# A change to a kernel

A Trainium2 kernel in Tile. Each change is traced through the code before it is run; then its result is given, and at the end why.

## The inputs

The reference program's inputs, by name, type and shape:

~~~text
x: float32 [64, 256, 256]
adj: int32 [64, 256, 256]
L0_gnn_W: float32 [256, 256]
L0_gnn_a: float32 [512, 1]
L0_ffn_W_in: float32 [256, 1160]
L0_ffn_conv_w: float32 [640, 4]
L0_ffn_conv_b: float32 [640]
L0_ffn_dt_bias: float32 [8]
L0_ffn_A_log: float32 [8]
L0_ffn_D: float32 [8]
L0_ffn_norm_w: float32 [512]
L0_ffn_W_out: float32 [512, 256]
L0_ffn_W_lin: float32 [256, 256]
L0_ffn_b_lin: float32 [256]
L1_gnn_adj: float32 [1]
L1_gnn_weight: float32 [4, 256, 256]
L1_gnn_bias: float32 [256]
L1_ffn_gate_w: float32 [256, 8]
L1_ffn_gate_b: float32 [8]
L1_ffn_w1: float32 [8, 256, 1024]
L1_ffn_b1: float32 [8, 1024]
L1_ffn_w2: float32 [8, 1024, 256]
L1_ffn_b2: float32 [8, 256]
~~~

## The kernel

This version passes the check below. Parts that the changes do not touch are left out, as marked.

~~~python
import math
from contextlib import ExitStack
import concourse.bass as bass
import concourse.tile as tile
from concourse import mybir
from concourse._compat import with_exitstack
from concourse.masks import make_identity
F32 = mybir.dt.float32
I32 = mybir.dt.int32
AF = mybir.ActivationFunctionType
ALU = mybir.AluOpType
AX = mybir.AxisListType
PSUM = bass.MemoryType.PSUM
DRAM = bass.MemoryType.DRAM
P = 128
NEG_BIG = -9.0e15
FAR = float(1 << 20)
EXP_BITS = 0x7F800000
@with_exitstack
def gnn_mamba_rgcn_moe(ctx: ExitStack, tc: tile.TileContext, a: dict, out: bass.AP):
    nc = tc.nc
    x, adj = a["x"], a["adj"]
    B, N, D = x.shape
    assert N == 256 and D == 256 and B % 2 == 0
    T = B * N
    NG = B // 2
    NH = a["L0_ffn_A_log"].shape[0]
    DI = a["L0_ffn_norm_w"].shape[0]
    DPROJ = a["L0_ffn_W_in"].shape[1]
    R = a["L1_gnn_weight"].shape[0]
    E, _, F = a["L1_ffn_w1"].shape
    NCT = DI // P
    NFT = F // P
    CAP = max(1, math.ceil(1.25 * T / E))
    ST = -(-CAP // P)
    CAPP = ST * P
    NS = E * ST
    EPS = 1e-5
    def row(ap):
        return ap.rearrange("(o d) -> o d", o=1)
    ctx.enter_context(nc.allow_non_contiguous_dma("small parameter vectors"))
    const = ctx.enter_context(tc.tile_pool(name="const", bufs=1))
    dram = ctx.enter_context(tc.tile_pool(name="dram", bufs=1, space=DRAM))
    x3d = dram.tile([T, D], F32, name="x3d")
    ident = const.tile([P, P], F32, name="ident")
    make_identity(nc, ident)
    tri = const.tile([P, 3, P], F32, name="tri")
    nc.gpsimd.memset(tri, 1.0)
    for blk in (0, 2):
        nc.gpsimd.affine_select(
            out=tri[:, blk, :], in_=tri[:, blk, :], compare_op=ALU.is_ge, fill=0.0,
            base=0, pattern=[[1, P]], channel_multiplier=-1,
        )
    trif = tri.rearrange("p k c -> p (k c)")
    upper, ones_pp = tri[:, 0, :], tri[:, 1, :]
    ones_col = tri[:, 1, 0:1]
    mhalf = const.tile([P, 4], F32, name="mhalf")
    nc.gpsimd.memset(mhalf, -0.5)
    iota_i = const.tile([P, NS + P + E], I32, name="iota_i")
    nc.gpsimd.iota(iota_i[:, 0:NS], pattern=[[1, NS]], base=0, channel_multiplier=0)
    nc.gpsimd.iota(iota_i[:, NS : NS + P], pattern=[[1, P]], base=0, channel_multiplier=0)
    nc.gpsimd.iota(iota_i[:, NS + P :], pattern=[[1, E]], base=0, channel_multiplier=0)
    iota_f = const.tile([P, NS + P + E], F32, name="iota_f")
    nc.vector.tensor_copy(iota_f, iota_i)
    iota_hi, iota_lo, iota_e = iota_f[:, 0:NS], iota_f[:, NS : NS + P], iota_f[:, NS + P :]
    tok_i = const.tile([P, T // P], I32, name="tok_i")
    nc.gpsimd.iota(tok_i, pattern=[[P, T // P]], base=1, channel_multiplier=1)
    tok1 = const.tile([P, T // P], F32, name="tok1")
    nc.vector.tensor_copy(tok1, tok_i)
    gidx = const.tile([P, NS], I32, name="gidx")
    sidx = const.tile([P, NS], I32, name="sidx")
    coef = const.tile([P, NS], F32, name="coef")
    b1t = const.tile([P, E, NFT], F32, name="b1t")
    pass1 = ctx.enter_context(ExitStack())
    wts = pass1.enter_context(tc.tile_pool(name="wts", bufs=1))
    wx = wts.tile([P, 2, D + 2], F32, name="wx")
    nc.sync.dma_start(out=wx[:, :, 0:D], in_=a["L0_gnn_W"].rearrange("(k p) o -> p k o", p=P))
    win = wts.tile([P, 2, DPROJ], F32, name="win")
    nc.scalar.dma_start(out=win, in_=a["L0_ffn_W_in"].rearrange("(k p) o -> p k o", p=P))
    wrel = wts.tile([P, R, 2, D], F32, name="wrel")
# ... lines 81 to 84 left out
    gw = wts.tile([P, 2, E], F32, name="gw")
    nc.scalar.dma_start(out=gw, in_=a["L1_ffn_gate_w"].rearrange("(k p) e -> p k e", p=P))
    gb = wts.tile([P, E], F32, name="gb")
    nc.scalar.dma_start(out=gb, in_=row(a["L1_ffn_gate_b"]).broadcast_to([P, E]))
    blin = wts.tile([P, D], F32, name="blin")
    nc.scalar.dma_start(out=blin, in_=row(a["L0_ffn_b_lin"]).broadcast_to([P, D]))
    brel = wts.tile([P, D], F32, name="brel")
    nc.scalar.dma_start(out=brel, in_=row(a["L1_gnn_bias"]).broadcast_to([P, D]))
    dtb = wts.tile([P, NH], F32, name="dtb")
    nc.scalar.dma_start(out=dtb, in_=row(a["L0_ffn_dt_bias"]).broadcast_to([P, NH]))
    aneg = wts.tile([P, NH], F32, name="aneg")
    nc.scalar.dma_start(out=aneg, in_=row(a["L0_ffn_A_log"]).broadcast_to([P, NH]))
    nc.scalar.activation(aneg, aneg, AF.Exp)
    nc.vector.tensor_scalar(aneg, aneg, -1.0, None, ALU.mult)
    dch = wts.tile([P, NCT], F32, name="dch")
# ... lines 100 to 104 left out
    cw = wts.tile([P, NCT + 1, 4], F32, name="cw")
    nc.sync.dma_start(out=cw, in_=a["L0_ffn_conv_w"].rearrange("(c p) k -> p c k", p=P))
    nc.vector.tensor_scalar(cw, cw, 0.5, None, ALU.mult)
    cb = wts.tile([P, NCT + 1], F32, name="cb")
    nc.sync.dma_start(out=cb, in_=a["L0_ffn_conv_b"].rearrange("(c p) -> p c", p=P))
    nc.vector.tensor_scalar(cb, cb, 0.5, None, ALU.mult)
    wa2 = wts.tile([P, 2, P], F32, name="wa2")
    wf = wts.tile([P, NCT, D], F32, name="wf")
    with tc.tile_pool(name="prep", bufs=1) as prep, tc.tile_pool(
        name="prep_ps", bufs=2, space=PSUM
    ) as prep_ps:
        av = prep.tile([P, 2, D], F32, name="av")
# ... lines 117 to 121 left out
        prod = prep.tile([P, 4, D], F32, name="prod")
# ... lines 123 to 129 left out
        nw = prep.tile([P, NCT], F32, name="nw")
        nc.sync.dma_start(out=nw, in_=a["L0_ffn_norm_w"].rearrange("(c p) -> p c", p=P))
        wo = prep.tile([P, NCT, D], F32, name="wo")
        nc.sync.dma_start(out=wo, in_=a["L0_ffn_W_out"].rearrange("(c p) d -> p c d", p=P))
        wl = prep.tile([P, 2, D], F32, name="wl")
        nc.sync.dma_start(out=wl, in_=a["L0_ffn_W_lin"].rearrange("(k p) d -> p k d", p=P))
        woT = prep.tile([P, 2, DI], F32, name="woT")
        for k in range(2):
            ps = prep_ps.tile([P, DI], F32, tag="ps", name="ps")
            for c in range(NCT):
                nc.tensor.transpose(
                    ps[:, c * P : (c + 1) * P], wo[:, c, k * P : (k + 1) * P], ident
                )
            nc.vector.tensor_copy(woT[:, k, :], ps)
        for c in range(NCT):
            ps = prep_ps.tile([P, D], F32, tag="ps", name="ps")
            for k in range(2):
                nc.tensor.matmul(
                    ps, lhsT=woT[:, k, c * P : (c + 1) * P], rhs=wl[:, k, :],
                    start=(k == 0), stop=(k == 1),
                )
            nc.vector.tensor_scalar(wf[:, c, :], ps, nw[:, c : c + 1], None, ALU.mult)
        b1r = prep.tile([E * NFT, P], F32, name="b1r")
        nc.sync.dma_start(out=b1r, in_=a["L1_ffn_b1"].rearrange("e (k p) -> (e k) p", p=P))
        ps = prep_ps.tile([P, E * NFT], F32, tag="ps", name="ps")
        nc.tensor.transpose(ps, b1r, ident[: E * NFT, : E * NFT])
        nc.vector.tensor_copy(b1t.rearrange("p e k -> p (e k)"), ps)
    def layernorm(pool, src, dst, n):
        st = pool.tile([P, 4, 6], F32, tag="st", name="st")
        mv = pool.tile([P, 4, 2], F32, tag="mv", name="mv")
        ve = pool.tile([P, 4], F32, tag="ve", name="ve")
        rs = pool.tile([P, 4], F32, tag="rs", name="rs")
        for j in range(n):
            nc.vector.bn_stats(st[:, j, :], src[:, j, :])
        for j in range(n):
            nc.vector.bn_aggr(mv[:, j, :], st[:, j, :])
        nc.vector.tensor_scalar(ve[:, :n], mv[:, :n, 1], EPS, None, ALU.add)
        nc.gpsimd.tensor_tensor(rs[:, :n], ve[:, :n], mhalf[:, :n], ALU.pow)
        for j in range(n):
            nc.vector.tensor_scalar(
                dst[:, j, :], src[:, j, :], mv[:, j, 0:1], rs[:, j : j + 1],
                ALU.subtract, ALU.mult,
            )
    def transposed(ps_pool, src, dst, n):
        for k in range(2):
            ps = ps_pool.tile([P, 512], F32, tag="ps", name="ps")
            for j in range(n):
                nc.tensor.transpose(
                    ps[:, j * P : (j + 1) * P], src[:, j, k * P : (k + 1) * P], ident
                )
            nc.scalar.copy(dst[:, k, : n * P], ps[:, : n * P])
    xv = x.rearrange("b (h p) d -> p (b h) d", p=P)
    adjv = adj.rearrange("b (h p) n -> p (b h) n", p=P)
    x3v = x3d.rearrange("(t p) d -> p t d", p=P)
    outv = out.rearrange("b (h p) d -> p (b h) d", p=P)
    xp = pass1.enter_context(tc.tile_pool(name="xp", bufs=3))
    ap1 = pass1.enter_context(tc.tile_pool(name="ap1", bufs=1))
    two = pass1.enter_context(tc.tile_pool(name="two", bufs=2))
    sm = pass1.enter_context(tc.tile_pool(name="sm", bufs=2))
    dr2 = pass1.enter_context(tc.tile_pool(name="dr2", bufs=2, space=DRAM))
    acc = pass1.enter_context(tc.tile_pool(name="acc", bufs=1, space=PSUM))
    psp = pass1.enter_context(tc.tile_pool(name="psp", bufs=7, space=PSUM))
    def psum():
        return psp.tile([P, 512], F32, tag="ps", name="ps")
    inv = acc.tile([P, 2 * NS], F32, name="inv")
    seen = sm.tile([P, E], F32, tag="seen", name="seen", bufs=10)
    nc.vector.memset(seen, 0.0)
    route = {"seen": seen}
    def front(g, st):
        js = slice(4 * g, 4 * g + 4)
        xt = st["x"] = xp.tile([P, 4, D], F32, tag="x", name="x")
        nc.sync.dma_start(out=xt, in_=xv[:, js, :])
        adji = ap1.tile([P, 4, N], I32, tag="adji", name="adji")
        nc.sync.dma_start(out=adji, in_=adjv[:, js, :])
        adjf = st["adjf"] = two.tile([P, 4, N], F32, tag="adjf", name="adjf")
        nc.scalar.copy(adjf, adji)
        xn = ap1.tile([P, 4, D], F32, tag="xn", name="xn")
        layernorm(sm, xt, xn, 4)
        yield 0
        xnT = ap1.tile([P, 2, 512], F32, tag="xnT", name="xnT")
        transposed(psp, xn, xnT, 4)
        yield 1
        wh = ap1.tile([P, 4, D + 2], F32, tag="wh", name="wh")
        for j in range(4):
            ps = psum()
            for k in range(2):
                nc.tensor.matmul(
                    ps[:, : D + 2], lhsT=xnT[:, k, j * P : (j + 1) * P], rhs=wx[:, k, :],
                    start=(k == 0), stop=(k == 1),
                )
            nc.scalar.copy(wh[:, j, :], ps[:, : D + 2])
            yield 0.9
        ps = psum()
        for k in range(2):
            nc.tensor.matmul(
                ps, lhsT=wa2[:, k, :], rhs=xnT[:, k, :], start=(k == 0), stop=(k == 1)
            )
        ev = ap1.tile([P, 4, N], F32, tag="ev", name="ev")
# ... lines 228 to 235 left out
        hide = ap1.tile([P, 4, N], F32, tag="xn", name="hide")
        nc.vector.tensor_scalar(hide, adjf, 0.0, NEG_BIG, ALU.is_le, ALU.mult)
        mx = sm.tile([P, 4], F32, tag="mx", name="mx")
        nc.vector.tensor_add(ev, ev, hide)
        nc.vector.tensor_reduce(mx, ev, AX.X, ALU.max, negate=True)
        den = sm.tile([P, 4], F32, tag="den", name="den")
# ... lines 242 to 246 left out
        rden = sm.tile([P, 4], F32, tag="rden", name="rden")
        nc.vector.reciprocal(rden, den)
        yield 0
        eT = ap1.tile([P, 2, 2, N], F32, tag="eT", name="eT")
# ... lines 251 to 273 left out
        xn = ap1.tile([P, 4, D], F32, tag="xn", name="xn")
        layernorm(sm, xt, xn, 4)
        yield 0
        xnT = ap1.tile([P, 2, 512], F32, tag="xnT", name="xnT")
# ... lines 278 to 280 left out
        ps = psum()
# ... lines 282 to 287 left out
        dv = sm.tile([P, 4, NH], F32, tag="dv", name="dv")
# ... lines 289 to 292 left out
        u = sm.tile([P, 4, NH], F32, tag="u", name="u")
        nc.vector.scalar_tensor_tensor(u, dv, -1.0, dv, ALU.mult, ALU.min)
        nc.scalar.activation(u, u, AF.Exp)
        s1 = sm.tile([P, 4, NH], F32, tag="s1", name="s1")
# ... lines 297 to 299 left out
        s2 = sm.tile([P, 4, NH], F32, tag="s2", name="s2")
        nc.vector.tensor_mul(s2, s1, s1)
        q1 = sm.tile([P, 4, NH], F32, tag="q1", name="q1")
# ... lines 303 to 307 left out
        dt = st["dt"] = sm.tile([P, 4, NH], F32, tag="dt", name="dt")
        nc.vector.scalar_tensor_tensor(dt, q1, 2.0, dv, ALU.mult, ALU.add)
        da = sm.tile([P, 4, NH], F32, tag="da", name="da")
        nc.vector.tensor_mul(da, dt, aneg.unsqueeze(1).to_broadcast([P, 4, NH]))
        yield 2.7
        gate = st["gate"] = two.tile([P, NCT, 512], F32, tag="gate", name="gate")
        for c in range(NCT):
# ... lines 315 to 320 left out
            th = two.tile([P, 512], F32, tag="th", name="th")
# ... lines 322 to 326 left out
        ps = psum()
# ... lines 328 to 336 left out
        csT = sm.tile([NH, 512], F32, tag="csT", name="csT", bufs=1)
        nc.scalar.copy(csT, ps[:NH, :])
        csd = dr2.tile([NH, 512], F32, tag="csd", name="csd")
# ... lines 340 to 342 left out
        for bi in range(2):
            t0, t1 = bi * N, bi * N + P
            dm = two.tile([P, NH, N + P], F32, tag="dm", name="dm")
# ... lines 346 to 352 left out
        ps = psum()
# ... lines 354 to 357 left out
        cs = st["cs"] = sm.tile([P, 4, NH], F32, tag="cs", name="cs")
        nc.scalar.copy(cs.rearrange("p j h -> p (j h)"), ps[:, : 4 * NH])
        yield 1.5
        xh = st["xh"] = two.tile([P, NCT, 512], F32, tag="xh", name="xh")
        bm = st["bm"] = two.tile([64, 512], F32, tag="bm", name="bm")
        cm = st["cm"] = two.tile([64, 512], F32, tag="cm", name="cm")
        for c in (NCT, *range(NCT)):
# ... lines 365 to 370 left out
            y = two.tile([P, 512], F32, tag="y", name="y")
# ... lines 372 to 376 left out
            for k in (2, 1, 0):
                d = 3 - k
                nc.vector.scalar_tensor_tensor(
                    y3[:, :, d:], p3[:, :, : N - d], cw[:, c, k : k + 1], y3[:, :, d:],
                    ALU.mult, ALU.add,
                )
            th = two.tile([P, 512], F32, tag="th", name="th")
            nc.scalar.activation(th, y, AF.Tanh)
            if c < NCT:
                nc.vector.scalar_tensor_tensor(
                    xh[:, c, :], th, 1.0, y, ALU.add, ALU.mult
                )
            else:
                nc.vector.scalar_tensor_tensor(
                    bm, th[0:64, :], 1.0, y[0:64, :], ALU.add, ALU.mult
                )
                nc.vector.scalar_tensor_tensor(
                    cm, th[64:128, :], 1.0, y[64:128, :], ALU.add, ALU.mult
                )
            yield 1.7
    def back(g, st):
        js = slice(4 * g, 4 * g + 4)
        xt, adjf, dt, cs = st["x"], st["adjf"], st["dt"], st["cs"]
        gate, xh, bm, cm, dec = st["gate"], st["xh"], st["bm"], st["cm"], st["dec"]
        for bi in range(2):
            t0, t1 = bi * N, bi * N + P
            ps = psum()
            nc.tensor.matmul(
                ps[:, 0:N], lhsT=bm[:, t0 : t0 + P], rhs=cm[:, t0 : t0 + N],
                start=True, stop=True,
            )
            nc.tensor.matmul(
                ps[:, N : N + P], lhsT=bm[:, t1 : t1 + P], rhs=cm[:, t1 : t1 + P],
                start=True, stop=True,
            )
            bc = two.tile([P, N + P], F32, tag="bc", name="bc")
            nc.vector.tensor_mul(bc, ps[:, : N + P], trif)
            dm = dec[bi]
            for h in range(NH):
                nc.vector.tensor_scalar(
                    dm[:, h, 0:N], dm[:, h, 0:N], cs[:, 2 * bi, h : h + 1], 0.0,
                    ALU.subtract, ALU.min,
                )
                nc.vector.tensor_scalar(
                    dm[:, h, N:], dm[:, h, N:], cs[:, 2 * bi + 1, h : h + 1], 0.0,
                    ALU.subtract, ALU.min,
                )
# ... lines 424 to 426 left out
        xdt = ap1.tile([P, 4, DI], F32, tag="xdt", name="xdt")
# ... lines 428 to 440 left out
        for c in range(NCT):
# ... lines 442 to 456 left out
            yt = two.tile([P, 512], F32, tag="th", name="yt")
# ... lines 458 to 464 left out
        for bi in range(2):
# ... lines 466 to 473 left out
            at = two.tile([P, 512], F32, tag="adjT", name="adjT")
# ... lines 475 to 477 left out
        ps = psum()
# ... lines 479 to 484 left out
        r2 = sm.tile([P, 4], F32, tag="r2", name="r2")
        nc.vector.tensor_scalar(r2, ps[:, 0:4], 1.0 / DI, 4.0 * EPS, ALU.mult, ALU.add)
        r2r = sm.tile([P, 4], F32, tag="r2r", name="r2r")
# ... lines 488 to 500 left out
        xn = ap1.tile([P, 4, D], F32, tag="xn2", name="xn2")
# ... lines 502 to 504 left out
        for bi in range(2):
            hr = ap1.tile([P, 2, R, N], F32, tag="hr", name="hr")
            for rp in range(R // 2):
                rel = two.tile([P, 2, 2, N], F32, tag="rel", name="rel")
# ... lines 509 to 513 left out
                for d in range(2):
                    ps = psum()
                    for k in range(2):
                        nc.tensor.matmul(
                            ps, lhsT=xn[:, 2 * bi + k, d * P : (d + 1) * P],
                            rhs=rel[:, k, :, :], start=(k == 0), stop=(k == 1),
                        )
                    nc.scalar.copy(
                        hr[:, d, 2 * rp : 2 * rp + 2, :].rearrange("p r n -> p (r n)"), ps
                    )
                    yield 1.7
            for h in range(2):
                j = 2 * bi + h
                ps = psum()
                for i in range(2 * R):
                    r, d = divmod(i, 2)
                    nc.tensor.matmul(
                        ps[:, :D], lhsT=hr[:, d, r, h * P : (h + 1) * P],
                        rhs=wrel[:, r, d, :], start=(i == 0), stop=(i == 2 * R - 1),
                    )
                nc.vector.tensor_add(xt[:, j, :], ps[:, :D], xt[:, j, :])
                yield 3.4
        nc.sync.dma_start(out=x3v[:, js, :], in_=xt)
        nc.sync.dma_start(out=outv[:, js, :], in_=xt)
        xn = ap1.tile([P, 4, D], F32, tag="xn2", name="xn3")
        layernorm(sm, xt, xn, 4)
        yield 0
        xnT = ap1.tile([P, 2, 512], F32, tag="xnT2", name="xnT3")
        transposed(psp, xn, xnT, 4)
        yield 1
        ps = psum()
        for j in range(4):
            for k in range(2):
                nc.tensor.matmul(
                    ps[:, j * E : (j + 1) * E], lhsT=xnT[:, k, j * P : (j + 1) * P],
                    rhs=gw[:, k, :], start=(k == 0), stop=(k == 1),
                )
        e3 = [P, 4, E]
        lg = sm.tile(e3, F32, tag="lg", name="lg")
# ... lines 553 to 556 left out
        lmx = sm.tile([P, 4], F32, tag="lmx", name="lmx")
        nc.vector.tensor_reduce(lmx, lg, AX.X, ALU.max)
        nc.vector.tensor_sub(lg, lg, lmx.unsqueeze(2).to_broadcast(e3))
        ex = sm.tile(e3, F32, tag="ex", name="ex")
        nc.scalar.activation(ex, lg, AF.Exp)
        prb = sm.tile([P, 4], F32, tag="prb", name="prb")
        nc.vector.tensor_reduce(prb, ex, AX.X, ALU.add)
        nc.vector.reciprocal(prb, prb)
        iob = iota_e.unsqueeze(1).to_broadcast(e3)
        nc.vector.tensor_scalar(lg, lg, 0.0, float(E), ALU.is_lt, ALU.mult)
        nc.vector.tensor_add(lg, lg, iob)
        ei = sm.tile([P, 4], F32, tag="ei", name="ei")
        nc.vector.tensor_reduce(ei, lg, AX.X, ALU.min)
        oh = sm.tile(e3, F32, tag="oh", name="oh")
        nc.vector.tensor_tensor(oh, iob, ei.unsqueeze(2).to_broadcast(e3), ALU.is_equal)
        yield 2.7
        ps = psum()
        for j in range(4):
            nc.tensor.matmul(
                ps[:, j * E : (j + 1) * E], lhsT=upper, rhs=oh[:, j, :],
                start=True, stop=False,
            )
            nc.tensor.matmul(
                ps[:, j * E : (j + 1) * E], lhsT=ones_pp, rhs=route["seen"],
                start=False, stop=True,
            )
            more = sm.tile([P, E], F32, tag="seen", name="seen", bufs=10)
            nc.vector.tensor_add(more, route["seen"], oh[:, j, :])
            route["seen"] = more
        cnt = sm.tile(e3, F32, tag="cnt", name="cnt")
        nc.vector.tensor_mul(cnt, ps[:, : 4 * E].rearrange("p (j e) -> p j e", j=4), oh)
        pos = sm.tile([P, 4], F32, tag="pos", name="pos")
        nc.vector.tensor_reduce(pos, cnt, AX.X, ALU.add)
        far = sm.tile([P, 4], F32, tag="far", name="far")
        nc.vector.tensor_scalar(far, pos, float(CAP), FAR, ALU.is_gt, ALU.mult)
        nc.vector.scalar_tensor_tensor(pos, pos, -1.0, far, ALU.add, ALU.add)
        nc.vector.scalar_tensor_tensor(pos, ei, float(CAPP), pos, ALU.mult, ALU.add)
        sl = sm.tile([P, 4], I32, tag="sl", name="sl")
        nc.vector.tensor_copy(sl, pos)
        slp = sm.tile([P, 2, 4], I32, tag="slp", name="slp")
        nc.vector.tensor_scalar(slp[:, 0, :], sl, P - 1, None, ALU.bitwise_and)
        nc.vector.tensor_scalar(slp[:, 1, :], sl, 7, None, ALU.logical_shift_right)
        slf = sm.tile([P, 2, 4], F32, tag="slf", name="slf")
        nc.vector.tensor_copy(slf, slp)
        yield 2.7
        for j in range(4):
            at_lo = two.tile([P, P], F32, tag="at_lo", name="at_lo")
            nc.vector.tensor_scalar(at_lo, iota_lo, slf[:, 0, j : j + 1], None, ALU.is_equal)
            at_hi = two.tile([P, 2, NS], F32, tag="at_hi", name="at_hi")
            nc.vector.tensor_scalar(
                at_hi[:, 0, :], iota_hi, slf[:, 1, j : j + 1],
                tok1[:, 4 * g + j : 4 * g + j + 1], ALU.is_equal, ALU.mult,
            )
            nc.vector.tensor_scalar(
                at_hi[:, 1, :], iota_hi, slf[:, 1, j : j + 1], prb[:, j : j + 1],
                ALU.is_equal, ALU.mult,
            )
            nc.tensor.matmul(
                inv, lhsT=at_lo, rhs=at_hi.rearrange("p k s -> p (k s)"),
                start=(g == 0 and j == 0), stop=(g == NG - 1 and j == 3),
            )
            yield 0.6
    FRONT, BACK = 37.0, 58.0
    def record(one, other):
        live = [[s, total, 0.0] for s, total in ((one, BACK), (other, FRONT)) if s]
        while live:
            turn = min(live, key=lambda s: s[2] / s[1])
            step = next(turn[0], None)
            if step is None:
                live.remove(turn)
            else:
                turn[2] += step
    states = [{} for _ in range(NG)]
    record(None, front(0, states[0]))
    for g in range(NG):
        record(
            back(g, states[g]), front(g + 1, states[g + 1]) if g + 1 < NG else None
        )
        states[g].clear()
    tf = two.tile([P, 2, NS], F32, tag="tf", name="tf", bufs=1)
    nc.vector.tensor_scalar(tf[:, 0, :], inv[:, 0:NS], -1.0, 0.0, ALU.add, ALU.max)
    nc.vector.tensor_copy(gidx, tf[:, 0, :])
    nc.vector.tensor_scalar(tf[:, 1, :], inv[:, 0:NS], 0.5, FAR, ALU.is_lt, ALU.mult)
    nc.vector.tensor_add(tf[:, 1, :], tf[:, 1, :], tf[:, 0, :])
    nc.vector.tensor_copy(sidx, tf[:, 1, :])
    nc.vector.tensor_copy(coef, inv[:, NS : 2 * NS])
    pass1.close()
    ew = ctx.enter_context(tc.tile_pool(name="ew", bufs=2))
    et = ctx.enter_context(tc.tile_pool(name="et", bufs=2))
    es = ctx.enter_context(tc.tile_pool(name="es", bufs=4))
    eps = ctx.enter_context(tc.tile_pool(name="eps", bufs=8, space=PSUM))
    outf = out.rearrange("b n d -> (b n) d")
    for e in range(E):
        w1 = ew.tile([P, 2, F], F32, tag="w1", name="w1")
        nc.sync.dma_start(out=w1, in_=a["L1_ffn_w1"][e].rearrange("(k p) f -> p k f", p=P))
        w2 = ew.tile([P, NFT, D], F32, tag="w2", name="w2")
        nc.sync.dma_start(out=w2, in_=a["L1_ffn_w2"][e].rearrange("(k p) d -> p k d", p=P))
        b2 = ew.tile([P, D], F32, tag="b2", name="b2")
        nc.sync.dma_start(out=b2, in_=a["L1_ffn_b2"][e : e + 1, :].broadcast_to([P, D]))
        for s0 in range(0, ST, 4):
            n = min(4, ST - s0)
            S = e * ST + s0
            xg = et.tile([P, 4, D], F32, tag="xg", name="xg", bufs=3)
            for i in range(n):
                nc.gpsimd.indirect_dma_start(
                    out=xg[:, i, :], out_offset=None, in_=x3d,
                    in_offset=bass.IndirectOffsetOnAxis(ap=gidx[:, S + i : S + i + 1], axis=0),
                )
            xn = et.tile([P, 4, D], F32, tag="xn", name="xn")
            layernorm(es, xg, xn, n)
            xnT = et.tile([P, 2, 512], F32, tag="xnT", name="xnT")
            transposed(eps, xn, xnT, n)
            hid = et.tile([P, NFT, 512], F32, tag="hid", name="hid")
            for f in range(NFT):
                ps = eps.tile([P, 512], F32, tag="ps", name="ps")
                for k in range(2):
                    nc.tensor.matmul(
                        ps[:, : n * P], lhsT=w1[:, k, f * P : (f + 1) * P],
                        rhs=xnT[:, k, : n * P], start=(k == 0), stop=(k == 1),
                    )
                nc.scalar.activation(
                    hid[:, f, : n * P], ps[:, : n * P], AF.Relu, bias=b1t[:, e, f : f + 1]
                )
            yv = et.tile([P, 4, D], F32, tag="yv", name="yv")
            for i in range(n):
                ps = eps.tile([P, 512], F32, tag="ps", name="ps")
                for f in range(NFT):
                    nc.tensor.matmul(
                        ps[:, :D], lhsT=hid[:, f, i * P : (i + 1) * P], rhs=w2[:, f, :],
                        start=(f == 0), stop=(f == NFT - 1),
                    )
                nc.vector.tensor_add(yv[:, i, :], ps[:, :D], b2)
                nc.scalar.activation(
                    yv[:, i, :], yv[:, i, :], AF.Copy, scale=coef[:, S + i : S + i + 1]
                )
            fin = et.tile([P, 4, D], I32, tag="fin", name="fin")
            nc.vector.tensor_scalar(
                fin[:, :n, :], yv[:, :n, :].bitcast(I32), EXP_BITS, EXP_BITS,
                ALU.bitwise_and, ALU.bitwise_xor,
            )
            lo = et.tile([P, 4, D], F32, tag="lo", name="lo")
            nc.vector.tensor_scalar(lo[:, :n, :], yv[:, :n, :], 0.0, 1e4, ALU.is_lt, ALU.mult)
            yf = et.tile([P, 4, D], F32, tag="yf", name="yf")
            nc.vector.tensor_scalar(yf[:, :n, :], yv[:, :n, :], 0.0, 1e4, ALU.is_gt, ALU.mult)
            nc.vector.tensor_sub(yf[:, :n, :], yf[:, :n, :], lo[:, :n, :])
            nc.vector.copy_predicated(yf[:, :n, :], fin[:, :n, :], yv[:, :n, :])
            nc.vector.tensor_add(yf[:, :n, :], yf[:, :n, :], xg[:, :n, :])
            for i in range(n):
                nc.gpsimd.indirect_dma_start(
                    out=outf,
                    out_offset=bass.IndirectOffsetOnAxis(
                        ap=sidx[:, S + i : S + i + 1], axis=0
                    ),
                    in_=yf[:, i, :], in_offset=None, bounds_check=T - 1, oob_is_err=False,
                )
_INS = [
    "x", "adj", "L0_gnn_W", "L0_gnn_a", "L0_ffn_W_in", "L0_ffn_conv_w", "L0_ffn_conv_b",
    "L0_ffn_dt_bias", "L0_ffn_A_log", "L0_ffn_D", "L0_ffn_norm_w", "L0_ffn_W_out",
    "L0_ffn_W_lin", "L0_ffn_b_lin", "L1_gnn_weight", "L1_gnn_bias", "L1_ffn_gate_w",
    "L1_ffn_gate_b", "L1_ffn_w1", "L1_ffn_b1", "L1_ffn_w2", "L1_ffn_b2",
]
def kernel(**inputs):
    import numpy as _np
    import concourse.bacc as _bacc
    import concourse.tile as _tile
    from concourse import mybir as _mybir
    from concourse.bass_utils import run_bass_kernel_spmd as _run
    nc = _bacc.Bacc("TRN2", target_bir_lowering=False, num_devices=1)
    arrays, args = {}, {}
    for name in _INS:
        v = _np.ascontiguousarray(inputs[name])
        arrays[f"in_{name}_dram"] = v
        args[name] = nc.dram_tensor(
            f"in_{name}_dram", v.shape, _mybir.dt.from_np(v.dtype), kind="ExternalInput"
        ).ap()
    out = nc.dram_tensor(
        "out_0_dram", inputs["x"].shape, _mybir.dt.from_np(_np.dtype("float32")),
        kind="ExternalOutput",
    ).ap()
# ... lines 736 to 740 left out
~~~

## The check

Each version is built for the chip and then run in the instruction-level simulator with its race detector on. The run must end, and the outputs must be finite and agree with the reference within bounds. A version can fail by a data race, a semaphore race, a deadlock, NaN or inf, wrong values, a read of memory that it has not written, or a refusal by the build. The simulator fills memory that was never written with NaN and refuses most reads of bytes that still belong to an earlier tile. Tile gives a tile its slot at its first write; tiles of one tag take their slots in the order in which the code first writes them, while other ready work may be reordered; a deadlock over slots is found when the kernel is built.

## Change 1, to the kernel above

~~~diff
--- before.py
+++ after.py
@@ -34,14 +34,16 @@
     CAP = max(1, math.ceil(1.25 * T / E))
     ST = -(-CAP // P)
     CAPP = ST * P
-    NS = E * ST
+    assert ST % 4 == 0
+    NB = ST // 4
+    DW = D + 2
     EPS = 1e-5
     def row(ap):
         return ap.rearrange("(o d) -> o d", o=1)
     ctx.enter_context(nc.allow_non_contiguous_dma("small parameter vectors"))
     const = ctx.enter_context(tc.tile_pool(name="const", bufs=1))
     dram = ctx.enter_context(tc.tile_pool(name="dram", bufs=1, space=DRAM))
-    x3d = dram.tile([T, D], F32, name="x3d")
+    slots = dram.tile([E * CAPP, DW], F32, name="slots")
     ident = const.tile([P, P], F32, name="ident")
     make_identity(nc, ident)
     tri = const.tile([P, 3, P], F32, name="tri")
@@ -56,21 +58,15 @@
     ones_col = tri[:, 1, 0:1]
     mhalf = const.tile([P, 4], F32, name="mhalf")
     nc.gpsimd.memset(mhalf, -0.5)
-    iota_i = const.tile([P, NS + P + E], I32, name="iota_i")
-    nc.gpsimd.iota(iota_i[:, 0:NS], pattern=[[1, NS]], base=0, channel_multiplier=0)
-    nc.gpsimd.iota(iota_i[:, NS : NS + P], pattern=[[1, P]], base=0, channel_multiplier=0)
-    nc.gpsimd.iota(iota_i[:, NS + P :], pattern=[[1, E]], base=0, channel_multiplier=0)
-    iota_f = const.tile([P, NS + P + E], F32, name="iota_f")
-    nc.vector.tensor_copy(iota_f, iota_i)
-    iota_hi, iota_lo, iota_e = iota_f[:, 0:NS], iota_f[:, NS : NS + P], iota_f[:, NS + P :]
+    iota_i = const.tile([P, E], I32, name="iota_i")
+    nc.gpsimd.iota(iota_i, pattern=[[1, E]], base=0, channel_multiplier=0)
+    iota_e = const.tile([P, E], F32, name="iota_e")
+    nc.vector.tensor_copy(iota_e, iota_i)
     tok_i = const.tile([P, T // P], I32, name="tok_i")
-    nc.gpsimd.iota(tok_i, pattern=[[P, T // P]], base=1, channel_multiplier=1)
-    tok1 = const.tile([P, T // P], F32, name="tok1")
-    nc.vector.tensor_copy(tok1, tok_i)
-    gidx = const.tile([P, NS], I32, name="gidx")
-    sidx = const.tile([P, NS], I32, name="sidx")
-    coef = const.tile([P, NS], F32, name="coef")
-    b1t = const.tile([P, E, NFT], F32, name="b1t")
+    nc.gpsimd.iota(tok_i, pattern=[[P, T // P]], base=0, channel_multiplier=1)
+    tok = const.tile([P, T // P], F32, name="tok")
+    nc.vector.tensor_copy(tok, tok_i)
+    b1d = dram.tile([E, P, NFT], F32, name="b1d")
     pass1 = ctx.enter_context(ExitStack())
     wts = pass1.enter_context(tc.tile_pool(name="wts", bufs=1))
     wx = wts.tile([P, 2, D + 2], F32, name="wx")
@@ -153,7 +149,9 @@
         nc.sync.dma_start(out=b1r, in_=a["L1_ffn_b1"].rearrange("e (k p) -> (e k) p", p=P))
         ps = prep_ps.tile([P, E * NFT], F32, tag="ps", name="ps")
         nc.tensor.transpose(ps, b1r, ident[: E * NFT, : E * NFT])
+        b1t = prep.tile([P, E, NFT], F32, name="b1t")
         nc.vector.tensor_copy(b1t.rearrange("p e k -> p (e k)"), ps)
+        nc.sync.dma_start(out=b1d.rearrange("e p k -> p e k"), in_=b1t)
     def layernorm(pool, src, dst, n):
         st = pool.tile([P, 4, 6], F32, tag="st", name="st")
         mv = pool.tile([P, 4, 2], F32, tag="mv", name="mv")
@@ -180,24 +178,28 @@
             nc.scalar.copy(dst[:, k, : n * P], ps[:, : n * P])
     xv = x.rearrange("b (h p) d -> p (b h) d", p=P)
     adjv = adj.rearrange("b (h p) n -> p (b h) n", p=P)
-    x3v = x3d.rearrange("(t p) d -> p t d", p=P)
     outv = out.rearrange("b (h p) d -> p (b h) d", p=P)
     xp = pass1.enter_context(tc.tile_pool(name="xp", bufs=3))
     ap1 = pass1.enter_context(tc.tile_pool(name="ap1", bufs=1))
     two = pass1.enter_context(tc.tile_pool(name="two", bufs=2))
     sm = pass1.enter_context(tc.tile_pool(name="sm", bufs=2))
     dr2 = pass1.enter_context(tc.tile_pool(name="dr2", bufs=2, space=DRAM))
-    acc = pass1.enter_context(tc.tile_pool(name="acc", bufs=1, space=PSUM))
-    psp = pass1.enter_context(tc.tile_pool(name="psp", bufs=7, space=PSUM))
+    psp = pass1.enter_context(tc.tile_pool(name="psp", bufs=8, space=PSUM))
     def psum():
         return psp.tile([P, 512], F32, tag="ps", name="ps")
-    inv = acc.tile([P, 2 * NS], F32, name="inv")
+    blank = ap1.tile([P, 4, DW], F32, tag="wh", name="blank")
+    nc.gpsimd.memset(blank, FAR)
+    for i in range(E * NB):
+        nc.scalar.dma_start(
+            out=slots[i * 512 : (i + 1) * 512, :].rearrange("(p j) w -> p j w", p=P), in_=blank
+        )
     seen = sm.tile([P, E], F32, tag="seen", name="seen", bufs=10)
     nc.vector.memset(seen, 0.0)
     route = {"seen": seen}
     def front(g, st):
         js = slice(4 * g, 4 * g + 4)
-        xt = st["x"] = xp.tile([P, 4, D], F32, tag="x", name="x")
+        xr = st["x"] = xp.tile([P, 4, DW], F32, tag="x", name="x")
+        xt = xr[:, :, 0:D]
         nc.sync.dma_start(out=xt, in_=xv[:, js, :])
         adji = ap1.tile([P, 4, N], I32, tag="adji", name="adji")
         nc.sync.dma_start(out=adji, in_=adjv[:, js, :])
@@ -396,7 +398,8 @@
             yield 1.7
     def back(g, st):
         js = slice(4 * g, 4 * g + 4)
-        xt, adjf, dt, cs = st["x"], st["adjf"], st["dt"], st["cs"]
+        xr, adjf, dt, cs = st["x"], st["adjf"], st["dt"], st["cs"]
+        xt = xr[:, :, 0:D]
         gate, xh, bm, cm, dec = st["gate"], st["xh"], st["bm"], st["cm"], st["dec"]
         for bi in range(2):
             t0, t1 = bi * N, bi * N + P
@@ -533,8 +536,8 @@
                     )
                 nc.vector.tensor_add(xt[:, j, :], ps[:, :D], xt[:, j, :])
                 yield 3.4
-        nc.sync.dma_start(out=x3v[:, js, :], in_=xt)
         nc.sync.dma_start(out=outv[:, js, :], in_=xt)
+        nc.gpsimd.tensor_copy(xr[:, :, D], tok[:, js])
         xn = ap1.tile([P, 4, D], F32, tag="xn2", name="xn3")
         layernorm(sm, xt, xn, 4)
         yield 0
@@ -561,7 +564,7 @@
         nc.scalar.activation(ex, lg, AF.Exp)
         prb = sm.tile([P, 4], F32, tag="prb", name="prb")
         nc.vector.tensor_reduce(prb, ex, AX.X, ALU.add)
-        nc.vector.reciprocal(prb, prb)
+        nc.vector.reciprocal(xr[:, :, D + 1], prb)
         iob = iota_e.unsqueeze(1).to_broadcast(e3)
         nc.vector.tensor_scalar(lg, lg, 0.0, float(E), ALU.is_lt, ALU.mult)
         nc.vector.tensor_add(lg, lg, iob)
@@ -593,30 +596,15 @@
         nc.vector.scalar_tensor_tensor(pos, ei, float(CAPP), pos, ALU.mult, ALU.add)
         sl = sm.tile([P, 4], I32, tag="sl", name="sl")
         nc.vector.tensor_copy(sl, pos)
-        slp = sm.tile([P, 2, 4], I32, tag="slp", name="slp")
-        nc.vector.tensor_scalar(slp[:, 0, :], sl, P - 1, None, ALU.bitwise_and)
-        nc.vector.tensor_scalar(slp[:, 1, :], sl, 7, None, ALU.logical_shift_right)
-        slf = sm.tile([P, 2, 4], F32, tag="slf", name="slf")
-        nc.vector.tensor_copy(slf, slp)
-        yield 2.7
-        for j in range(4):
-            at_lo = two.tile([P, P], F32, tag="at_lo", name="at_lo")
-            nc.vector.tensor_scalar(at_lo, iota_lo, slf[:, 0, j : j + 1], None, ALU.is_equal)
-            at_hi = two.tile([P, 2, NS], F32, tag="at_hi", name="at_hi")
-            nc.vector.tensor_scalar(
-                at_hi[:, 0, :], iota_hi, slf[:, 1, j : j + 1],
-                tok1[:, 4 * g + j : 4 * g + j + 1], ALU.is_equal, ALU.mult,
-            )
-            nc.vector.tensor_scalar(
-                at_hi[:, 1, :], iota_hi, slf[:, 1, j : j + 1], prb[:, j : j + 1],
-                ALU.is_equal, ALU.mult,
-            )
-            nc.tensor.matmul(
-                inv, lhsT=at_lo, rhs=at_hi.rearrange("p k s -> p (k s)"),
-                start=(g == 0 and j == 0), stop=(g == NG - 1 and j == 3),
-            )
-            yield 0.6
-    FRONT, BACK = 37.0, 58.0
+        for j in range(4):
+            nc.gpsimd.indirect_dma_start(
+                out=slots,
+                out_offset=bass.IndirectOffsetOnAxis(ap=sl[:, j : j + 1], axis=0),
+                in_=xr[:, j, :], in_offset=None,
+                bounds_check=E * CAPP - 1, oob_is_err=False,
+            )
+        yield 0
+    FRONT, BACK = 37.0, 55.6
     def record(one, other):
         live = [[s, total, 0.0] for s, total in ((one, BACK), (other, FRONT)) if s]
         while live:
@@ -633,82 +621,141 @@
             back(g, states[g]), front(g + 1, states[g + 1]) if g + 1 < NG else None
         )
         states[g].clear()
-    tf = two.tile([P, 2, NS], F32, tag="tf", name="tf", bufs=1)
-    nc.vector.tensor_scalar(tf[:, 0, :], inv[:, 0:NS], -1.0, 0.0, ALU.add, ALU.max)
-    nc.vector.tensor_copy(gidx, tf[:, 0, :])
-    nc.vector.tensor_scalar(tf[:, 1, :], inv[:, 0:NS], 0.5, FAR, ALU.is_lt, ALU.mult)
-    nc.vector.tensor_add(tf[:, 1, :], tf[:, 1, :], tf[:, 0, :])
-    nc.vector.tensor_copy(sidx, tf[:, 1, :])
-    nc.vector.tensor_copy(coef, inv[:, NS : 2 * NS])
+    NBLK = E * NB
+    work = const.tile([1, 2, NBLK], I32, name="work")
+    count = const.tile([1, 1], I32, name="count")
+    ps = psum()
+    nc.tensor.matmul(ps[:, :E], lhsT=ones_pp, rhs=route["seen"], start=True, stop=True)
+    tot = sm.tile([P, E], F32, tag="tot", name="tot", bufs=1)
+    nc.vector.tensor_copy(tot, ps[:, :E])
+    nb = sm.tile([P, E], F32, tag="nb", name="nb", bufs=1)
+    nc.vector.tensor_scalar(nb, tot, 0.0, None, ALU.is_gt)
+    for s in range(1, NB):
+        nc.vector.scalar_tensor_tensor(nb, tot, 512.0 * s, nb, ALU.is_gt, ALU.add)
+    end = sm.tile([P, E], F32, tag="end", name="end", bufs=1)
+    nc.vector.tensor_copy(end, nb)
+    for e in range(1, E):
+        nc.vector.tensor_add(end[:, e : e + 1], end[:, e : e + 1], end[:, e - 1 : e])
+    blk_i = sm.tile([P, NBLK], I32, tag="blk_i", name="blk_i", bufs=1)
+    nc.gpsimd.iota(blk_i, pattern=[[1, NBLK]], base=0, channel_multiplier=0)
+    blk = sm.tile([P, NBLK], F32, tag="blk", name="blk", bufs=1)
+    nc.vector.tensor_copy(blk, blk_i)
+    we = sm.tile([P, NBLK], F32, tag="we", name="we", bufs=1)
+    nc.vector.tensor_scalar(we, blk, end[:, 0:1], None, ALU.is_ge)
+    wb = sm.tile([P, NBLK], F32, tag="wb", name="wb", bufs=1)
+    gap = sm.tile([P, E], F32, tag="gap", name="gap", bufs=1)
+    nc.vector.tensor_scalar(gap, nb, -1.0, float(NB), ALU.mult, ALU.add)
+    nc.vector.scalar_tensor_tensor(wb, we, gap[:, 0:1], blk, ALU.mult, ALU.add)
+    for e in range(1, E - 1):
+        past = sm.tile([P, NBLK], F32, tag="past", name="past")
+        nc.vector.tensor_scalar(past, blk, end[:, e : e + 1], None, ALU.is_ge)
+        nc.vector.tensor_add(we, we, past)
+        nc.vector.scalar_tensor_tensor(wb, past, gap[:, e : e + 1], wb, ALU.mult, ALU.add)
+    nc.vector.tensor_scalar(wb, wb, float(NBLK - 1), None, ALU.min)
+    nc.vector.tensor_copy(work[:, 0, :], we[0:1, :])
+    nc.vector.tensor_copy(work[:, 1, :], wb[0:1, :])
+    nc.vector.tensor_copy(count, end[0:1, E - 1 : E])
     pass1.close()
     ew = ctx.enter_context(tc.tile_pool(name="ew", bufs=2))
     et = ctx.enter_context(tc.tile_pool(name="et", bufs=2))
     es = ctx.enter_context(tc.tile_pool(name="es", bufs=4))
     eps = ctx.enter_context(tc.tile_pool(name="eps", bufs=8, space=PSUM))
     outf = out.rearrange("b n d -> (b n) d")
-    for e in range(E):
-        w1 = ew.tile([P, 2, F], F32, tag="w1", name="w1")
-        nc.sync.dma_start(out=w1, in_=a["L1_ffn_w1"][e].rearrange("(k p) f -> p k f", p=P))
-        w2 = ew.tile([P, NFT, D], F32, tag="w2", name="w2")
-        nc.sync.dma_start(out=w2, in_=a["L1_ffn_w2"][e].rearrange("(k p) d -> p k d", p=P))
-        b2 = ew.tile([P, D], F32, tag="b2", name="b2")
-        nc.sync.dma_start(out=b2, in_=a["L1_ffn_b2"][e : e + 1, :].broadcast_to([P, D]))
-        for s0 in range(0, ST, 4):
-            n = min(4, ST - s0)
-            S = e * ST + s0
-            xg = et.tile([P, 4, D], F32, tag="xg", name="xg", bufs=3)
-            for i in range(n):
-                nc.gpsimd.indirect_dma_start(
-                    out=xg[:, i, :], out_offset=None, in_=x3d,
-                    in_offset=bass.IndirectOffsetOnAxis(ap=gidx[:, S + i : S + i + 1], axis=0),
-                )
-            xn = et.tile([P, 4, D], F32, tag="xn", name="xn")
-            layernorm(es, xg, xn, n)
-            xnT = et.tile([P, 2, 512], F32, tag="xnT", name="xnT")
-            transposed(eps, xn, xnT, n)
-            hid = et.tile([P, NFT, 512], F32, tag="hid", name="hid")
+    w1v = a["L1_ffn_w1"].rearrange("e (k p) f -> e p k f", p=P)
+    w2v = a["L1_ffn_w2"].rearrange("e (k p) d -> e p k d", p=P)
+    slotv = slots.rearrange("(i j p) w -> i p j w", p=P, j=4)
+    SP = mybir.EngineType.SP
+    why = "the list is made of block and expert numbers, clamped to their ranges"
+    def fetch(i):
+        st = {}
+        we = nc.values_load(
+            work[0:1, 0, i : i + 1], engines=[SP], min_val=0, max_val=E - 1,
+            skip_runtime_bounds_check_because=why,
+        )
+        wb = nc.values_load(
+            work[0:1, 1, i : i + 1], engines=[SP], min_val=0, max_val=NBLK - 1,
+            skip_runtime_bounds_check_because=why,
+        )
+        st["xg"] = xg = et.tile([P, 4, DW], F32, tag="xg", name="xg", bufs=3)
+        nc.sync.dma_start(
+            out=xg, in_=slotv[bass.ds(wb, 1)].rearrange("o p j w -> p (o j) w")
+        )
+        st["w1"] = w1 = ew.tile([P, 2, F], F32, tag="w1", name="w1")
+        nc.sync.dma_start(out=w1, in_=w1v[bass.ds(we, 1)].rearrange("o p k f -> p (o k) f"))
+        st["w2"] = w2 = ew.tile([P, NFT, D], F32, tag="w2", name="w2")
+        nc.sync.dma_start(out=w2, in_=w2v[bass.ds(we, 1)].rearrange("o p k d -> p (o k) d"))
+        st["b1"] = b1 = ew.tile([P, NFT], F32, tag="b1", name="b1")
+        nc.sync.dma_start(
+            out=b1, in_=b1d[bass.ds(we, 1)].rearrange("o p k -> p (o k)")
+        )
+        st["b2"] = b2 = ew.tile([P, D], F32, tag="b2", name="b2")
+        nc.sync.dma_start(out=b2, in_=a["L1_ffn_b2"][bass.ds(we, 1), :].broadcast_to([P, D]))
+        return st
+    def norm(st):
+        st["xn"] = xn = et.tile([P, 4, D], F32, tag="xn", name="xn")
+        layernorm(es, st["xg"][:, :, 0:D], xn, 4)
+    def turn(st):
+        st["xnT"] = xnT = et.tile([P, 2, 512], F32, tag="xnT", name="xnT")
+        transposed(eps, st["xn"], xnT, 4)
+    def experts(st, nxt):
+        xg, xnT, b2 = st["xg"], st["xnT"], st["b2"]
+        place = es.tile([P, 4], I32, tag="place", name="place")
+        nc.vector.tensor_copy(place, xg[:, :, D])
+        hid = et.tile([P, NFT, 512], F32, tag="hid", name="hid")
+        for f in range(NFT):
+            ps = eps.tile([P, 512], F32, tag="ps", name="ps")
+            for k in range(2):
+                nc.tensor.matmul(
+                    ps, lhsT=st["w1"][:, k, f * P : (f + 1) * P], rhs=xnT[:, k, :],
+                    start=(k == 0), stop=(k == 1),
+                )
+            nc.scalar.activation(hid[:, f, :], ps, AF.Relu, bias=st["b1"][:, f : f + 1])
+        if nxt:
+            norm(nxt)
+        yv = et.tile([P, 4, D], F32, tag="yv", name="yv")
+        for i in range(4):
+            ps = eps.tile([P, 512], F32, tag="ps", name="ps")
             for f in range(NFT):
-                ps = eps.tile([P, 512], F32, tag="ps", name="ps")
-                for k in range(2):
-                    nc.tensor.matmul(
-                        ps[:, : n * P], lhsT=w1[:, k, f * P : (f + 1) * P],
-                        rhs=xnT[:, k, : n * P], start=(k == 0), stop=(k == 1),
-                    )
-                nc.scalar.activation(
-                    hid[:, f, : n * P], ps[:, : n * P], AF.Relu, bias=b1t[:, e, f : f + 1]
-                )
-            yv = et.tile([P, 4, D], F32, tag="yv", name="yv")
-            for i in range(n):
-                ps = eps.tile([P, 512], F32, tag="ps", name="ps")
-                for f in range(NFT):
-                    nc.tensor.matmul(
-                        ps[:, :D], lhsT=hid[:, f, i * P : (i + 1) * P], rhs=w2[:, f, :],
-                        start=(f == 0), stop=(f == NFT - 1),
-                    )
-                nc.vector.tensor_add(yv[:, i, :], ps[:, :D], b2)
-                nc.scalar.activation(
-                    yv[:, i, :], yv[:, i, :], AF.Copy, scale=coef[:, S + i : S + i + 1]
-                )
-            fin = et.tile([P, 4, D], I32, tag="fin", name="fin")
-            nc.vector.tensor_scalar(
-                fin[:, :n, :], yv[:, :n, :].bitcast(I32), EXP_BITS, EXP_BITS,
-                ALU.bitwise_and, ALU.bitwise_xor,
-            )
-            lo = et.tile([P, 4, D], F32, tag="lo", name="lo")
-            nc.vector.tensor_scalar(lo[:, :n, :], yv[:, :n, :], 0.0, 1e4, ALU.is_lt, ALU.mult)
-            yf = et.tile([P, 4, D], F32, tag="yf", name="yf")
-            nc.vector.tensor_scalar(yf[:, :n, :], yv[:, :n, :], 0.0, 1e4, ALU.is_gt, ALU.mult)
-            nc.vector.tensor_sub(yf[:, :n, :], yf[:, :n, :], lo[:, :n, :])
-            nc.vector.copy_predicated(yf[:, :n, :], fin[:, :n, :], yv[:, :n, :])
-            nc.vector.tensor_add(yf[:, :n, :], yf[:, :n, :], xg[:, :n, :])
-            for i in range(n):
-                nc.gpsimd.indirect_dma_start(
-                    out=outf,
-                    out_offset=bass.IndirectOffsetOnAxis(
-                        ap=sidx[:, S + i : S + i + 1], axis=0
-                    ),
-                    in_=yf[:, i, :], in_offset=None, bounds_check=T - 1, oob_is_err=False,
-                )
+                nc.tensor.matmul(
+                    ps[:, :D], lhsT=hid[:, f, i * P : (i + 1) * P], rhs=st["w2"][:, f, :],
+                    start=(f == 0), stop=(f == NFT - 1),
+                )
+            nc.vector.tensor_add(yv[:, i, :], ps[:, :D], b2)
+            nc.scalar.activation(
+                yv[:, i, :], yv[:, i, :], AF.Copy, scale=xg[:, i, D + 1 : D + 2]
+            )
+            if nxt and i == 1:
+                turn(nxt)
+        fin = et.tile([P, 4, D], I32, tag="fin", name="fin")
+        nc.vector.tensor_scalar(
+            fin, yv.bitcast(I32), EXP_BITS, EXP_BITS, ALU.bitwise_and, ALU.bitwise_xor
+        )
+        lo = et.tile([P, 4, D], F32, tag="lo", name="lo")
+        nc.vector.tensor_scalar(lo, yv, 0.0, 1e4, ALU.is_lt, ALU.mult)
+        yf = et.tile([P, 4, D], F32, tag="yf", name="yf")
+        nc.vector.tensor_scalar(yf, yv, 0.0, 1e4, ALU.is_gt, ALU.mult)
+        nc.vector.tensor_sub(yf, yf, lo)
+        nc.vector.copy_predicated(yf, fin, yv)
+        nc.vector.tensor_add(yf, yf, xg[:, :, 0:D])
+        for i in range(4):
+            nc.gpsimd.indirect_dma_start(
+                out=outf,
+                out_offset=bass.IndirectOffsetOnAxis(ap=place[:, i : i + 1], axis=0),
+                in_=yf[:, i, :], in_offset=None, bounds_check=T - 1, oob_is_err=False,
+            )
+    blocks = nc.values_load(
+        count[0:1, 0:1], min_val=0, max_val=NBLK,
+        skip_runtime_bounds_check_because="a sum of E numbers of at most NB",
+    )
+    cur = fetch(0)
+    norm(cur)
+    turn(cur)
+    with ExitStack() as nest:
+        for i in range(NBLK):
+            nest.enter_context(tc.If(blocks > i))
+            nxt = None; cur = fetch(i); norm(cur); turn(cur)
+            experts(cur, nxt)
+            cur = nxt
 _INS = [
     "x", "adj", "L0_gnn_W", "L0_gnn_a", "L0_ffn_W_in", "L0_ffn_conv_w", "L0_ffn_conv_b",
     "L0_ffn_dt_bias", "L0_ffn_A_log", "L0_ffn_D", "L0_ffn_norm_w", "L0_ffn_W_out",
~~~

### Trace

1. Hunks in order.
 - Header: `NS` goes; `assert ST % 4 == 0`, `NB`, `DW = D + 2` arrive. DRAM tile `x3d` becomes `slots` of [E*CAPP, 258].
 - Constants: `iota_e` gets its own tile, `tok` starts at 0, `gidx`, `sidx`, `coef` go, and `b1d` is a DRAM tile.
 - prep: `b1t` is a prep tile, stored to `b1d`.
 - Pools: `acc` goes and `psp` has 8 buffers. `blank` (tag "wh") is stored over `slots`.
 - front/back: tag "x" becomes [P,4,258]; column D holds the token and D+1 the gate.
 - Routing: the `inv` matmuls give way to four indirect scatters into `slots`.
 - After the loop: `work` and `count` are built on VectorE.
 - Expert phase: register loads, dynamic-slice DMAs and nested `tc.If` blocks. Inside each `If`: `nxt = None; cur = fetch(i); norm(cur); turn(cur)`.

2. PSUM. `psp` has `bufs=8` of [P,512] F32, which is 2 KiB or one bank each. The Trainium skill's PSUM page gives 8 banks per partition, so the pool takes all of them. `acc` is gone, and `prep_ps` closes with its `with` before `psp` opens. The later `eps` with 8 follows `pass1.close()`. The sum is at most 8 in each phase and fits.

3. Are all rows of `slots` written before they are read? The blank loop has E*NB trips of 512 rows. CAPP = ST*128 = NB*512, so the trips cover rows 0 to E*CAPP-1. Trip 0 covers 0..511 and the last ends at E*NB*512. The source is [128,4,258] and the destination "(p j) w -> p j w" gives [128,4,258]. `nc.gpsimd.memset(blank, FAR)` fills all 258 columns. No row stays NaN.

4. `blank` shares tag "wh" with `wh` ([P,4,D+2], the same size, one buffer). `blank` is first written before `front(0)` writes `wh`, so `wh` waits for the E*NB stores to finish. Those stores depend only on the memset, so there is no cycle.

5. Scatter order. The blank stores are on the scalar queue and the scatters on gpsimd. Completion order across queues cannot be assumed, but both name the tile `slots`, and Tile records that write-after-write dependency and places the wait. The scatter names the whole `slots` tile as its output, so it overlaps every blank store. The reads `slotv[bass.ds(wb, 1)]` come from the same tile, so they depend on the scatters.

6. Indices. `upper` and `ones_pp` give an inclusive rank `pos`, starting at 1. Then `pos - 1 + far + ei*CAPP`: the first token of expert 0 gets row 0, and the first of expert 2 gets 2*CAPP. The CAP-th token of an expert gets CAP-1, below CAPP. A dropped token gets at least 2^20, which exceeds `E*CAPP - 1` and is skipped under `oob_is_err=False`; its output row keeps `xt` from the `outv` store. Values stay below 2^24, so fp32 is exact. No two kept tokens share a row, so the repeated-index hazard does not arise.

7. Scattered rows: `in_=xr[:, j, :]` reads 258 columns. Columns 0..255 are `xt`. Column 256 is `nc.gpsimd.tensor_copy(xr[:, :, D], tok[:, js])`, shapes [P,4] both, SBUF only and so legal on GpSimd. Column 257 is `nc.vector.reciprocal(xr[:, :, D + 1], prb)`. Both precede the scatter and are recorded on the tile. The token is p + 128*(4g+j); `outf` row (b n) with n = h*128+p is the same number. The hidden lines that touch `xt` get a [P,4,256] slice with row step 258, which `xt[:, j, :]` accepts.

8. `tok_i` has base 0 rather than 1; the former -1 correction in `tf` has gone with it. The old users of `prb` as a gate are all in the removed block. `b1t` is written in prep and stored to `b1d` as "e p k -> p e k"; [P,E,NFT] agrees on both sides.

9. Work list. `ones_pp` times `seen` puts the count of each expert on every partition. `nb` is (tot>0) plus (tot>512s) for s=1..NB-1, so at most NB. `end` is the running sum, column by column, each add reading the column before. Take NB=5 and nb=[2,5,1,...]: end=[2,7,8,...], gap=[3,0,4,...]. Entry 0: we=0, wb=0. Entry 2: past0=1, so we=1, wb=2+3=5, which is expert 1 block 0. Entry 7: past0 and past1, so we=2, wb=7+3+0=10, expert 2 block 0. Past the end, we is at most E-1, and wb is clamped to NBLK-1. The first `wb` instruction reads `we` before the loop adds to it, when it still equals the first comparison. Values convert exactly to I32.

10. Do `work` and `count` survive `pass1.close()`? They come from `const`, which stays open. Sources `we`, `wb`, `end` are in `sm`; the copies into `work` and `count` read them, and Tile holds their release until those copies are done.

11. The changed loop. Before it: `cur = fetch(0)`, `norm(cur)`, `turn(cur)`. Trip 0 enters `If(blocks > 0)`, then rebinds `cur` to a second fetch(0). Is the first set a slot leak? Its w1, w2, b1, b2 have only their loading DMA as accessor, xg is read by `norm`, xn by `turn`, and xnT has only its writers. All those finish without help from the `If`, so every slot becomes free. ew has 2 buffers: set A, then trip 0 in the other, then trip 1 reuses A's. xg has 3.

12. Trip i: fetch(i), norm, turn, then `experts(cur, None)`; `if nxt:` is false twice, so nothing dereferences None. `cur = nxt` leaves None, but the next trip assigns `cur` before use. A middle trip, i=7, uses `work[0:1, 0, 7:8]`. The last is i=NBLK-1, inside the list; no fetch reaches index NBLK. Each `If` is nested in the one before, so a slot reused in trip i+1 comes from a trip that did run. Within a trip, consumers follow their own producers: no tile is awaited whose releaser lies in a later `If`.

13. Dynamic slices. `slotv` is row i*512+j*128+p; merging (o j) with o=1 gives [P,4,258]. `w1v` gives [P,2,F], `w2v` [P,NFT,D], `b1d` [P,NFT], b2 a [1,D] row broadcast. Each matches its tile. Registers are loaded on SP, the engine that issues those DMAs; `blocks` names no engine restriction, as the `If` needs. How many registers the builder can hold is not shown; each SP pair is dead after its five DMAs.

14. Blank rows in the last block of an expert: 256 values of 2^20 have mean 2^20 exactly and variance 0, so xn is 0 and `rs` finite. Then yv is a modest number times 2^20, finite. `place` becomes 2^20, above T-1, so the row is dropped. Real rows: `scale=xg[:, i, D + 1 : D + 2]` is a [P,1] F32 SBUF operand, legal on ScalarE. `copy_predicated` and the clamps keep their earlier semantics on full 4-tiles.

15. Final writes: `outv` stores then scatter to `outf`, both on the tensor `out`, tracked by Tile as dependencies. An expert row is written once, so the order of scatters among blocks does not alter values.

16. Weighing. The doubled first fetch and the missing prefetch cost time, not values. The riskiest new access is the dynamic read of `slots` inside the `If`; it closes on `in_=slotv[bass.ds(wb, 1)]` naming the tile that both blank stores and scatters write, with `wb` clamped. What remains open is builder behaviour with deep nesting and registers, and the shape assertion. The forecast is that the version passes.

Verdict before the run: it passes the check (chance of passing: 80 in 100).

### Result

The version passed the check.

## Why change 1 passed

A near version deadlocked:

~~~text
DeadlockException: Deadlock detected!
Tile xg_21781 (needed by I-21774, BassTileConditionalBlock from kernel.py::753) is waiting for a slot of tag 'xg' (without tag= or offset=, a tile's tag is its name) of pool 'et' (bufs=3); only 2 of that tag's slots are held (by xg_21582, xg_21631), but this control-flow block can't start until as many are free as its body uses.
If the tiles on a line above must be live at the same time, raise bufs= for their tag or give some of them another tag.
  line 783, in kernel: with _tile.TileContext(nc) as tc:
~~~

From that version to this one:

~~~diff
--- before.py
+++ after.py
@@ -754,5 +754,5 @@
         for i in range(NBLK):
             nest.enter_context(tc.If(blocks > i))
-            nxt = fetch(i + 1) if i + 1 < NBLK else None
+            nxt = None; cur = fetch(i); norm(cur); turn(cur)
             experts(cur, nxt)
             cur = nxt
~~~

The risky place is the nest of `tc.If(blocks > i)` over tags with few slots. The message states the rule: a control-flow block "can't start until as many are free as its body uses". A tile that is held when the block starts, and last read inside it, cannot be released first.

The near version built this with `nxt = fetch(i + 1) if i + 1 < NBLK else None`: `xg` was fetched before the next `If`, but `experts` read it (columns `D` and `D + 1`, and the add into `yf`) inside that `If`. Two of three `xg` slots were held, leaving one, so the waiting body used at least two. Likely one of xg_21582 and xg_21631 was such a carried tile; the message does not say what each was.

Here `nxt = None; cur = fetch(i); norm(cur); turn(cur)` fetches and consumes each set in the same body, before the next `If` is entered. `cur = nxt` carries only None. The outer `cur = fetch(0)` is also safe: its `xg` is last read by `norm`, since that set never reaches `experts`. The cost is one repeated fetch, `norm` and `turn`, and no prefetch across blocks. The pass shows nothing about the chip.

The trace in hindsight. The forecast was right. Steps 11 and 12 decided it: step 11 shows that the first set is freed "without help from the `If`", and step 12 that no awaited tile has its releaser in a later `If`. Neither states the rule in the message, that a control-flow block can't start until as many slots are free as its body uses.

Step 12 has one false count: "`if nxt:` is false twice". `if nxt:` is tested once per trip, and `if nxt and i == 1` four times. The conclusion is unaffected.

The run settles step 16's doubt about nesting and registers for the tested shapes, and shows that `assert ST % 4 == 0` held. Steps 6 and 14 compared 2^20 with `E*CAPP - 1` and `T-1` without working out the sizes; step 7 rested partly on left-out lines that use `xt`.

To carry over. When work is placed in nested `tc.If` blocks, list for each tag the tiles held when a block starts, and where too few slots remain, fetch and consume each set in the same body before the next `tc.If`, as here.
